# A change to a kernel

A Trainium2 kernel in Tile for eight cores. Each change is traced through the code before it is run; then its result is given, and at the end why.

## The reference

~~~python
import numpy as np
import jax
import jax.numpy as jnp
def _softmax(x, axis=-1):
    return jax.nn.softmax(x, axis=axis)
def _gelu(x):
    return jax.nn.gelu(x, approximate=True)
def _silu(x):
    return jax.nn.silu(x)
def _sigmoid(x):
    return jax.nn.sigmoid(x)
def _layernorm(x, axis=-1, eps=1e-5):
    m = jnp.mean(x, axis=axis, keepdims=True)
    v = jnp.var(x, axis=axis, keepdims=True)
    return (x - m) / jnp.sqrt(v + eps)
def _scatter_add(tgt, idx, src, axis=0):
    return tgt.at[idx].add(src)
def _segment_sum(src, seg, n):
    return jax.ops.segment_sum(src, seg, n)
kernel_name = 'mk_adj_preln_d2_adj_512_ac8174'
def setup_float32(seed: int = 0):
    np.random.seed(seed)
    _w = jnp.asarray
    def _rec_inputs():
        import jax
        import jax.numpy as jnp
        _gk = jax.random.key(0)
        x = -0.0002928 + 1 * jax.random.normal(jax.random.fold_in(_gk, 1), (3327, 512), jnp.float32)
        _a = jax.random.bernoulli(jax.random.fold_in(_gk, 2), 0.00961827, (3327, 3327))
        _a = jnp.logical_or(_a, jnp.eye(3327, dtype=bool))
        _af = _a.astype(jnp.float32)
        adj = _af
        return x, adj
    x, adj = _rec_inputs()
    def _L0_gnn_setup():
        import jax, jax.numpy as jnp
        import numpy as np
        N = 8192
        F_IN = 512
        F_OUT = 512
        DENSITY = 0.01
        key = jax.random.key(0)
        k_x, k_adj, k_w, k_b = jax.random.split(key, 4)
        input_features = jax.random.normal(k_x, (N, F_IN), dtype=jnp.float32)
        adj = (jax.random.uniform(k_adj, (N, N)) < DENSITY).astype(jnp.float32)
        idx = jnp.arange(N)
        adj = adj.at[idx, idx].set(1.0)
        W = jax.random.normal(k_w, (F_IN, F_OUT), dtype=jnp.float32) / np.sqrt(F_IN)
        b = jax.random.normal(k_b, (F_OUT,), dtype=jnp.float32) * 0.01
        return {'input_features': input_features, 'adj': adj, 'W': W, 'b': b}
    _L0_gnn_all = _L0_gnn_setup()
    _L0_gnn_in = {k: v for k, v in _L0_gnn_all.items() if k in ('W', 'b', )}
    del _L0_gnn_all
    def _L1_gnn_setup():
        import jax, jax.numpy as jnp
        import numpy as np
        N_HEADS = 4
        N_HIDDEN = 512
        SLOPE = 0.01
        NEG = -1000000000.0
        key = jax.random.key(0)
        k1, k2, k3, k4 = jax.random.split(key, 4)
        N, F_IN = (8192, 512)
        h = jax.random.normal(k1, (N, F_IN), dtype=jnp.float32)
        W = jax.random.normal(k2, (F_IN, N_HIDDEN * N_HEADS), dtype=jnp.float32) * 0.05
        a = jax.random.normal(k3, (N_HEADS, 2 * N_HIDDEN, 1), dtype=jnp.float32) * 0.05
        adj_mat = jnp.where(jax.random.uniform(k4, (N, N)) < 0.01, 0.0, NEG).astype(jnp.float32)
        return {'h': h, 'adj_mat': adj_mat, 'W': W, 'a': a}
    _L1_gnn_all = _L1_gnn_setup()
    _L1_gnn_in = {k: v for k, v in _L1_gnn_all.items() if k in ('W', 'a', )}
    del _L1_gnn_all
    return {
        "x": x,
        "adj": adj,
        "L0_gnn_W": _L0_gnn_in["W"],
        "L0_gnn_b": _L0_gnn_in["b"],
        "L1_gnn_W": _L1_gnn_in["W"],
        "L1_gnn_a": _L1_gnn_in["a"],
    }
def reference_float32(x, adj, L0_gnn_W, L0_gnn_b, L1_gnn_W, L1_gnn_a):
    import jax
    import jax.numpy as jnp
    def _L0_gnn_ref(input_features, adj, W, b):
        import jax, jax.numpy as jnp
        import numpy as np
        N = 8192
        F_IN = 512
        F_OUT = 512
        DENSITY = 0.01
        A = (adj != 0).astype(input_features.dtype)
        hidden = input_features @ W + b
        deg = jnp.sum(A, axis=0)
        return A @ hidden / deg[:, None]
    def _L1_gnn_ref(h, adj_mat, W, a):
        import jax, jax.numpy as jnp
        import numpy as np
        N_HEADS = 4
        N_HIDDEN = 512
        SLOPE = 0.01
        NEG = -1000000000.0
        N = h.shape[0]
        ht = (h @ W).reshape(N, N_HEADS, N_HIDDEN).transpose(1, 0, 2)
        a_src = a[:, :N_HIDDEN, 0]
        a_dst = a[:, N_HIDDEN:, 0]
        src = jnp.einsum('hnd,hd->hn', ht, a_src)
        dst = jnp.einsum('hnd,hd->hn', ht, a_dst)
        e = jax.nn.leaky_relu(src[:, :, None] + dst[:, None, :], SLOPE) + adj_mat[None]
        att = jax.nn.softmax(e, axis=-1)
        h_prime = jnp.einsum('hij,hjd->hid', att, ht)
        return h_prime.mean(axis=0)
    h = jnp.maximum(_layernorm(x, axis=-1), 0.0)
    x = x + _L0_gnn_ref(h, adj, L0_gnn_W, L0_gnn_b)
    h = jnp.maximum(_layernorm(x, axis=-1), 0.0)
    x = x + _L1_gnn_ref(h, adj, L1_gnn_W, L1_gnn_a)
    return x
_drawn_inputs = setup_float32
def setup_float32(seed=0):
    import zlib
    import numpy as np
    out = dict(_drawn_inputs(seed))
    spreads = {}
    factors = {'L0_gnn_b': 6.089, 'L1_gnn_a': 5.031}
    for name, (base, spread) in spreads.items():
        noise = np.random.default_rng([zlib.crc32(name.encode()), seed]).standard_normal(out[name].shape)
        drawn = base * np.exp(spread * noise) if base else spread * noise
        out[name] = jnp.asarray(drawn.astype(out[name].dtype))
    for name, factor in factors.items():
        out[name] = (out[name] * factor).astype(out[name].dtype)
    return out
def setup_inputs():
    return {k: jnp.asarray(v).astype(jnp.bfloat16) for k, v in setup_float32(0).items()}
def reference(**inputs):
    out = reference_float32(**{k: v.astype(jnp.float32) for k, v in inputs.items()})
    return jax.tree.map(lambda v: v.astype(jnp.bfloat16), out)
~~~

## The kernel

This version passes the check below.

~~~python
import concourse.bass as bass
import concourse.tile as tile
from concourse import mybir
from concourse.libnrt import (
    PhysicalAddress,
    get_dma_mask_from_physical,
    logical_to_physical_core_id,
)
N = 3327
F = 512
NP = 3328
NT = 26
LI = 416
H = 4
DUP = 3296
FP = mybir.dt.float32
BF = mybir.dt.bfloat16
ALU = mybir.AluOpType
ACT = mybir.ActivationFunctionType
AX = mybir.AxisListType
ET = mybir.EngineType
GROUP = [list(range(8))]
PS = [128, 128, 128, 32]
RCLAMP = 1.1420073898156842e26
EPS = 1e-5
def input_shard_spec():
    return {}
def isl(t):
    return slice(128 * t, 128 * t + PS[t])
def kernel(tc, ins, outs):
    nc = tc.nc
    x, adj = ins["x"], ins["adj"]
    W0, b0 = ins["L0_gnn_W"], ins["L0_gnn_b"]
    W1, a1 = ins["L1_gnn_W"], ins["L1_gnn_a"]
    out = outs[0]
    pid = nc.partition_id()
    lrow = nc.s_assert_within(
        3072 + 32 * pid - (pid + 1) // 8, 3072, 3295,
        skip_runtime_bounds_check_because="pid is in range(8)",
    )
    with (
        tc.sbuf_pool(name="sb", bufs=1) as sb,
        tc.sbuf_pool(name="wk", bufs=2) as wk,
        tc.psum_pool(name="pa", bufs=4) as pa,
        tc.psum_pool(name="pb", bufs=4) as pb,
        tc.manual_schedule(engines={ET.PE, ET.DVE, ET.Activation, ET.Pool, ET.SP}),
    ):
        ident = sb.tile([128, 128], BF, name="ident")
        misc = sb.tile([128, 12, F], BF, name="misc")
        xo, w0, wsl = misc[:, 0:4, :], misc[:, 4:8, :], misc[:, 8:12, :]
        s1 = misc[:].rearrange("p t f -> p (t f)")[:, 0 : 13 * LI].rearrange(
            "p (j i) -> p j i", i=LI
        )
        adjn = sb.tile([128, 4, NP], BF, name="adjn")
        ptb = adjn[:].rearrange("p t n -> p (t n)")[:, 0 : NT * LI].rearrange(
            "p (j i) -> p j i", i=LI
        )
        adjp = sb.tile([128, 4, 256], BF, name="adjp")
        xall = sb.tile([128, NT, F], BF, name="xall")
        b2 = sb.tile([2, F], BF, name="b2")
        w1 = sb.tile([128, 4, 2048], BF, name="w1")
        asl = sb.tile([128, F], BF, name="asl")
        at = sb.tile([128, NT, LI], BF, name="at")
        ea = sb.tile([128, NT, LI], BF, name="ea")
        degp = sb.tile([128, NT], FP, name="degp")
        degm = sb.tile([128, 8, 3], FP, name="degm")
        degl = sb.tile([32, 8], FP, name="degl")
        rdeg = sb.tile([128, 4], FP, name="rdeg")
        h1all = sb.tile([128, NT, F], BF, name="h1all")
        waown = sb.tile([128, 4], FP, name="waown")
        waall = sb.tile([128, 8, 4], FP, name="waall")
        wab = sb.tile([128, 4, 8], BF, name="wab")
        wad = sb.tile([128, 4, 8], BF, name="wad")
        wsb = sb.tile([128, 4, H, 128], BF, name="wsb")
        x1 = sb.tile([128, 4, F], FP, name="x1")
        h1 = sb.tile([128, 4, F], BF, name="h1")
        aggT = sb.tile([128, 4, LI], BF, name="aggT")
        hT = sb.tile([128, 4, LI], BF, name="hT")
        downt = sb.tile([128, 4, H], FP, name="downt")
        dall = sb.tile([128, NT, H], FP, name="dall")
        vv = sb.tile([128, H, NT], FP, name="vv")
        vp = sb.tile([128, H, NT], FP, name="vp")
        rr = sb.tile([128, H, LI], BF, name="rr")
        mask = sb.tile([128, 1], FP, name="mask")
        nhalf = sb.tile([128, 4], FP, name="nhalf")
        ones4 = sb.tile([128, 1], BF, name="ones4")
        ones1 = sb.tile([128, 1], BF, name="ones1")
        outo = sb.tile([128, 4, F], BF, name="outo")
        outl = sb.tile([32, 8, F], BF, name="outl")
        mvx = sb.tile([128, 4, 2], FP, name="mvx")
        rsx = sb.tile([128, 4], FP, name="rsx")
        nmx = sb.tile([128, 4], FP, name="nmx")
        rsa = sb.tile([128, 4, 4], FP, name="rsa")
        hl = sb.tile([128, 4, 2], BF, name="hl")
        hlT = sb.tile([2, LI], BF, name="hlT")
        rsf = sb.tile([128, 4], FP, name="rsf")
        def load_adj(c0, c1):
            c1a = min(c1, DUP)
            nc.sync.dma_start(
                out=adjn[:, 0:3, c0:c1a],
                in_=adj[bass.ds(384 * pid, 384), c0:c1a].rearrange("(t p) c -> p t c", p=128),
            )
            nc.sync.dma_start(out=adjn[0:32, 3, c0:c1a], in_=adj[bass.ds(lrow, 32), c0:c1a])
        nc.sync.dma_start(
            out=xo[:, 0:3, :],
            in_=x[bass.ds(384 * pid, 384), :].rearrange("(t p) f -> p t f", p=128),
        )
        nc.sync.dma_start(out=xo[0:32, 3, :], in_=x[bass.ds(lrow, 32), :])
        load_adj(0, 768)
        load_adj(768, 2048)
        load_adj(2048, NP)
        nc.sync.dma_start(
            out=adjn[:, 0:3, DUP:NP],
            in_=adj[bass.ds(384 * pid, 384), DUP - 1 : N].rearrange("(t p) c -> p t c", p=128),
        )
        nc.sync.dma_start(
            out=adjn[0:32, 3, DUP:NP], in_=adj[bass.ds(lrow, 32), DUP - 1 : N]
        )
        def load_weights():
            nc.gpsimd.dma_start(out=b2[:], in_=b0[:].unsqueeze(0).to_broadcast([2, F]))
            nc.gpsimd.dma_start(out=w0, in_=W0[:, :].rearrange("(k p) f -> p k f", p=128))
            nc.gpsimd.dma_start(
                out=wsl,
                in_=W1[:, bass.ds((pid // 2) * 512, 512)].rearrange("(k p) f -> p k f", p=128),
            )
            af = a1[:, :, :].rearrange("h c o -> (h c o)")
            nc.gpsimd.dma_start(
                out=asl[:], in_=af[bass.ds(pid * 512, 512)].unsqueeze(0).to_broadcast([128, F])
            )
            nc.gpsimd.dma_start(out=w1[:], in_=W1[:, :].rearrange("(k p) f -> p k f", p=128))
        nc.vector.memset(adjn[32:64, 3, :], 0.0)
        nc.vector.memset(adjn[64:128, 3, :], 0.0)
        nc.vector.memset(ident[:], 1.0)
        nc.vector.memset(mask[:], 1.0)
        nc.vector.memset(nhalf[:], -0.5)
        nc.vector.memset(ones4[:], 4.0)
        nc.vector.memset(ones1[:], 1.0)
        nc.vector.memset(rsf[:], 0.0)
        nc.gpsimd.affine_select(
            out=ident[:], in_=ident[:], compare_op=ALU.is_equal, fill=0.0, base=0,
            pattern=[[-1, 128]], channel_multiplier=1,
        )
        nc.gpsimd.affine_select(
            out=mask[:], in_=mask[:], compare_op=ALU.not_equal, fill=0.0, base=-112,
            pattern=[[0, 1]], channel_multiplier=1,
        )
        def adj_T(jp):
            ps = pb.tile([128, 2, LI], BF, name="pt", tag="pb")
            for jj in range(2):
                jt = 2 * jp + jj
                for t in range(4):
                    p = PS[t]
                    if jt < 24:
                        src = adjn[:, t, 128 * jt : 128 * jt + 128]
                    else:
                        src = adjp[:, t, 128 * (jt - 24) : 128 * (jt - 23)]
                    nc.tensor.matmul(
                        ps[:, jj, isl(t)], lhsT=src, rhs=ident[:, :p],
                        is_transpose=True, start=True, stop=True,
                    )
            return ps
        def adj_evac(jp, ps, raw):
            if raw:
                nc.vector.tensor_copy(ea[:, 2 * jp : 2 * jp + 2, :], ps[:])
                src = ea[:, 2 * jp : 2 * jp + 2, :]
            else:
                src = ps
            for jj in range(2):
                jt = 2 * jp + jj
                nc.vector.tensor_scalar(
                    out=at[:, jt, :], in0=src[:, jj, :], scalar1=0.0, scalar2=0.0,
                    op0=ALU.not_equal, op1=ALU.add, accum_out=degp[:, jt : jt + 1],
                )
            if not raw:
                nc.scalar.activation(ea[:, 2 * jp : 2 * jp + 2, :], ps[:], ACT.Exp)
        acc = [None] * 4
        for t in (0, 3, 1, 2):
            acc[t] = pa.tile([128, 4, PS[t]], FP, name="acc", tag="pa")
        def mm(jt, t):
            for k in range(4):
                nc.tensor.matmul(
                    acc[t][:, k, :], lhsT=xall[:, jt, 128 * k : 128 * k + 128],
                    rhs=at[:, jt, isl(t)], start=(jt == 0 and k == 0),
                    stop=(jt == 25 and k == 3), skip_group_check=True,
                )
        nc.vector.memset(mvx[:], 1.0)
        st4 = wk.tile([128, 4, 6], FP, name="st4")
        for t in range(4):
            p = PS[t]
            nc.vector.bn_stats(out=st4[:p, t, :], in_=xo[:p, t, :])
        for t in range(4):
            p = PS[t]
            nc.vector.bn_aggr(out=mvx[:p, t, :], in_=st4[:p, t, :])
        ve4 = wk.tile([128, 4], FP, name="ve4")
        nc.vector.tensor_scalar_add(ve4[:], mvx[:, :, 1], EPS)
        nc.vector.tensor_scalar_mul(nmx[:], mvx[:, :, 0], -1.0)
        nc.gpsimd.tensor_tensor(out=rsx[:], in0=ve4[:], in1=nhalf[:], op=ALU.pow)
        nc.gpsimd.tensor_tensor(out=nmx[:], in0=nmx[:], in1=rsx[:], op=ALU.mult)
        def norm(t):
            p = PS[t]
            nc.scalar.activation(
                h1[:p, t, :], xo[:p, t, :], ACT.Relu,
                bias=nmx[:p, t : t + 1], scale=rsx[:p, t : t + 1],
            )
        collective_outs = [xall[:], h1all[:], waall[:], degm[:], degl[:], dall[:]]
        with tc.collective(replica_groups=GROUP, shared_outs=collective_outs, sems=11) as cc:
            s_wa, s_deg, s_h0, s_h1, s_h2, s_h3, s_d = cc.sems[0:7]
            s_x = cc.sems[7:11]
            def bcast(o, i, sem, **kw):
                return cc.remote_dma_broadcast_einops(o, i, remote_sem=sem, **kw)
            def bcast_rows(big, mine, t, sem):
                if t == 3:
                    inc = 0
                    for u in range(2):
                        inc += bcast(
                            big[:, 24 + u, :], mine[16 * u : 16 * u + 16, 3, :],
                            sem, repeat="R p f -> S (R p) f",
                        )
                    cc.wait_inc(sem, inc, acquire=[big[:, 24:26, :]])
                else:
                    dst = big[:, 0:24, :].rearrange("p (r t) f -> p r t f", r=8)[:, :, t, :]
                    inc = bcast(dst, mine[:, t, :], sem, repeat="R p f -> S p R f")
                    cc.wait_inc(sem, inc, acquire=[dst])
            junk = outo[:].rearrange("p t f -> p (t f)")
            def row_part(n, t):
                c0, c1 = ((0, 768), (768, 2048), (2048, DUP), (DUP + 1, NP))[n]
                nc.vector.tensor_scalar(
                    out=junk[:, 0 : c1 - c0], in0=adjn[:, t, c0:c1], scalar1=0.0,
                    scalar2=0.0, op0=ALU.not_equal, op1=ALU.add,
                    accum_out=rsa[:, t, n : n + 1],
                )
            RAW = (1, 4, 7)
            G0 = [3 * r for r in range(8)]
            JR = [3 * r + 1 for r in range(8)] + [3 * r + 2 for r in range(8)] + [24, 25]
            for jp in range(13):
                ps = adj_T(jp)
                if jp == 11:
                    for jt in G0[:4]:
                        for t in range(4):
                            mm(jt, t)
                adj_evac(jp, ps, jp in RAW)
                if jp == 0:
                    norm(0)
                    bcast_rows(xall, h1, 0, s_x[0])
                    norm(1)
                    bcast_rows(xall, h1, 1, s_x[1])
                if jp == 2:
                    norm(2)
                    norm(3)
                    bcast_rows(xall, h1, 2, s_x[2])
                    bcast_rows(xall, h1, 3, s_x[3])
                    for t in range(4):
                        nc.gpsimd.tensor_copy(
                            adjp[:, t, :].rearrange("p (u r q) -> p u r q", u=2, q=16),
                            adjn[:, t, 3072:3328].rearrange("p (r u q) -> p u r q", u=2, q=16),
                        )
                    load_weights()
            nc.vector.tensor_scalar_mul(at[:, 24, :], at[:, 24, :], mask[:])
            for jp in RAW:
                nc.scalar.activation(
                    ea[:, 2 * jp : 2 * jp + 2, :], ea[:, 2 * jp : 2 * jp + 2, :], ACT.Exp
                )
            inc = bcast(degm[:], degp[:, 0:24], s_deg, rearrange="R p (S t) -> S p R t")
            for u in range(2):
                inc += bcast(
                    degl[16 * u : 16 * u + 16, :].unsqueeze(2),
                    degp[:, 24 + u : 25 + u], s_deg, rearrange="R (S p) c -> S p R c",
                )
            cc.wait_inc(s_deg, inc, acquire=[degm[:], degl[:]])
            for t in range(4):
                for n in range(4):
                    row_part(n, t)
            nc.vector.tensor_scalar_mul(ea[:, 24, :], ea[:, 24, :], mask[:])
            nc.vector.tensor_reduce(out=rsf[:], in_=rsa[:], axis=AX.X, op=ALU.add)
            nc.vector.tensor_copy(hl[:, :, 0], rsf[:])
            nc.vector.tensor_tensor(
                out=hl[:, :, 1], in0=rsf[:], in1=hl[:, :, 0], op=ALU.subtract
            )
            for k in range(4):
                nc.vector.scalar_tensor_tensor(
                    out=outo[:, k, :], in0=wsl[:, k, :], scalar=1.0, in1=asl[:],
                    op0=ALU.mult, op1=ALU.mult, accum_out=waown[:, k : k + 1],
                )
            inc = bcast(waall[:], waown[:], s_wa, repeat="R p f -> S p R f")
            cc.wait_inc(s_wa, inc, acquire=[waall[:]])
            for jt in G0[4:]:
                for t in range(4):
                    mm(jt, t)
            dg = wk.tile([128, 4], FP, name="dg")
            nc.vector.tensor_reduce(
                out=dg[:, 0:3], in_=degm[:].rearrange("p r t -> p t r"), axis=AX.X, op=ALU.add
            )
            nc.vector.tensor_reduce(out=dg[0:32, 3:4], in_=degl[:], axis=AX.X, op=ALU.add)
            nc.vector.reciprocal(rdeg[:, 0:3], dg[:, 0:3])
            nc.vector.reciprocal(rdeg[0:32, 3:4], dg[0:32, 3:4])
            def fin(t, a=0, b=18):
                for jt in JR[a:b]:
                    mm(jt, t)
                if b == 18:
                    nc.scalar.copy(aggT[:, :, isl(t)], acc[t][:, :, :])
            def bias_rows():
                hp = pb.tile([2, LI], BF, name="hp", tag="pb")
                for t in range(4):
                    p = PS[t]
                    nc.tensor.transpose(hp[:, isl(t)], hl[:p, t, :], ident[:p, :p])
                nc.vector.tensor_copy(hlT[:], hp[:])
            lnb = {}
            def lin0_mm(t):
                p = PS[t]
                ps = pb.tile([128, F], FP, name="pw", tag="pb")
                for k in range(4):
                    nc.tensor.matmul(
                        ps[:p], lhsT=aggT[:, k, isl(t)], rhs=w0[:, k, :],
                        start=(k == 0), stop=False,
                    )
                nc.tensor.matmul(ps[:p], lhsT=hlT[:, isl(t)], rhs=b2[:], start=False, stop=True)
                return ps
            def lin0_ln(t, ps):
                p = PS[t]
                nc.vector.scalar_tensor_tensor(
                    out=x1[:p, t, :], in0=ps[:p], scalar=rdeg[:p, t : t + 1],
                    in1=xo[:p, t, :], op0=ALU.mult, op1=ALU.add,
                )
                st = wk.tile([128, 6], FP, name="st")
                mv = wk.tile([128, 2], FP, name="mv")
                ve = wk.tile([128, 1], FP, name="ve1")
                rs = wk.tile([128, 1], FP, name=f"rs1{t}")
                nm = wk.tile([128, 1], FP, name=f"nm1{t}")
                nc.vector.bn_stats(out=st[:p], in_=x1[:p, t, :])
                nc.vector.bn_aggr(out=mv[:p], in_=st[:p])
                nc.vector.tensor_scalar_add(ve[:p], mv[:p, 1:2], EPS)
                nc.gpsimd.tensor_tensor(out=rs[:p], in0=ve[:p], in1=nhalf[:p, 0:1], op=ALU.pow)
                nc.vector.tensor_scalar_mul(nm[:p], mv[:p, 0:1], -1.0)
                nc.gpsimd.tensor_tensor(out=nm[:p], in0=nm[:p], in1=rs[:p], op=ALU.mult)
                lnb[t] = (rs, nm)
            def lin0_out(t):
                p = PS[t]
                rs, nm = lnb[t]
                nc.scalar.activation(
                    h1[:p, t, :], x1[:p, t, :], ACT.Relu, bias=nm[:p], scale=rs[:p]
                )
            def lin0_send(t):
                bcast_rows(h1all, h1, t, [s_h0, s_h1, s_h2, s_h3][t])
            def wa_prep():
                nc.vector.tensor_copy(wab[:], waall[:].rearrange("p r k -> p k r"))
                wdst = waall[:].rearrange("p (h s) k -> p k h s", s=2)
                nc.vector.tensor_copy(wad[:, :, 0:4], wdst[:, :, :, 1])
                wlo = wk.tile([128, 4, 4], FP, name="wlo")
                nc.vector.tensor_tensor(
                    out=wlo[:], in0=wdst[:, :, :, 1], in1=wad[:, :, 0:4], op=ALU.subtract
                )
                nc.vector.tensor_copy(wad[:, :, 4:8], wlo[:])
                for h in range(H):
                    nc.gpsimd.tensor_copy(
                        wsb[:, :, h, :],
                        wab[:, :, 2 * h : 2 * h + 1].to_broadcast([128, 4, 128]),
                    )
            def proj(t):
                p = PS[t]
                ps = pb.tile([128, 4, 128], BF, name="tp", tag="pb")
                for k in range(4):
                    nc.tensor.transpose(
                        ps[:, k, :p], h1[:p, t, 128 * k : 128 * k + 128], ident[:p, :p]
                    )
                nc.scalar.copy(hT[:, :, isl(t)], ps[:, :, :p])
            def proj_d(t):
                p = PS[t]
                dp = pb.tile([128, 8], FP, name="dp", tag="pb")
                for k in range(4):
                    nc.tensor.matmul(
                        dp[:p], lhsT=hT[:, k, isl(t)], rhs=wad[:, k, :],
                        start=(k == 0), stop=(k == 3),
                    )
                dlo = wk.tile([128, 4], FP, name="dlo")
                nc.vector.tensor_copy(dlo[:p], dp[:p, 4:8])
                nc.vector.tensor_tensor(
                    out=downt[:p, t, :], in0=dp[:p, 0:4], in1=dlo[:p], op=ALU.add
                )
            sps = []
            def sproj(h, t):
                for k in range(4):
                    nc.tensor.matmul(
                        sps[h][:, isl(t)], lhsT=wsb[:, k, h, :], rhs=hT[:, k, isl(t)],
                        start=(k == 0), stop=(k == 3),
                    )
            def d_bcast():
                inc = bcast(
                    dall[:, 0:24, :].rearrange("p (r t) h -> p r (t h)", r=8),
                    downt[:, 0:3, :].rearrange("p t h -> p (t h)"),
                    s_d, repeat="R p f -> S p R f",
                )
                for u in range(2):
                    inc += bcast(
                        dall[:, 24 + u, :], downt[16 * u : 16 * u + 16, 3, :],
                        s_d, repeat="R p f -> S (R p) f",
                    )
                cc.wait_inc(s_d, inc, acquire=[dall[:]])
            bias_rows()
            fin(0)
            fin(1, 0, 3)
            ps0 = lin0_mm(0)
            lin0_ln(0, ps0)
            wa_prep()
            fin(1, 3, 18)
            lin0_out(0)
            lin0_send(0)
            fin(3)
            ps1 = lin0_mm(1)
            lin0_ln(1, ps1)
            ps3 = lin0_mm(3)
            lin0_ln(3, ps3)
            proj(0)
            lin0_out(1)
            lin0_send(1)
            sps += [pa.tile([128, LI], FP, name="sp", tag="pa") for _ in range(2)]
            fin(2)
            lin0_out(3)
            lin0_send(3)
            proj(1)
            proj_d(0)
            ps2 = lin0_mm(2)
            lin0_ln(2, ps2)
            proj(3)
            proj_d(1)
            proj_d(3)
            for h in range(2):
                for t in (0, 1, 3):
                    sproj(h, t)
            lin0_out(2)
            sps += [pa.tile([128, LI], FP, name="sp", tag="pa") for _ in range(2)]
            for h in (2, 3):
                for t in (0, 1, 3):
                    sproj(h, t)
            proj(2)
            proj_d(2)
            d_bcast()
            lin0_send(2)
        dm = wk.tile([128, 4], BF, name="dm")
        nc.vector.tensor_reduce(
            out=dm[:], in_=dall[:].rearrange("p t h -> p h t"), axis=AX.X, op=ALU.max
        )
        sproj(0, 2)
        sproj(1, 2)
        dbp = pb.tile([128, H, 128], FP, name="dbp", tag="pb")
        for h in range(H):
            nc.tensor.matmul(
                dbp[:, h, :], lhsT=dm[:, h : h + 1].to_broadcast([128, 128]), rhs=ident[:],
                start=True, stop=True,
            )
        sproj(2, 2)
        sproj(3, 2)
        dmx = wk.tile([128, 4], FP, name="dmx")
        dz = wk.tile([128, 4], FP, name="dz")
        dd = wk.tile([128, H, NT], FP, name="dd")
        def factors(a, b):
            nc.vector.tensor_reduce(out=dmx[:, a:b], in_=dbp[:, a:b, :], axis=AX.X, op=ALU.max)
            nc.vector.tensor_scalar_mul(dz[:, a:b], dmx[:, a:b], 0.99)
            nc.vector.tensor_tensor(
                out=dd[:, a:b, :], in0=dall[:, :, a:b].rearrange("p t h -> p h t"),
                in1=dmx[:, a:b].unsqueeze(2).to_broadcast([128, b - a, NT]), op=ALU.subtract,
            )
            for h in range(a, b):
                nc.scalar.activation(
                    rr[:, h, :], sps[h][:], ACT.Exp, bias=dz[:, h : h + 1], scale=0.99
                )
            nc.scalar.activation(vv[:, a:b, :], dd[:, a:b, :], ACT.Exp)
            nc.scalar.activation(vp[:, a:b, :], dd[:, a:b, :], ACT.Exp, scale=0.01)
        def clamp(h):
            nc.vector.tensor_scalar_min(rr[:, h, :], rr[:, h, :], RCLAMP)
        factors(0, 1)
        clamp(0)
        def p_lin(h, pt, j0):
            for jt in (j0, j0 + 1):
                nc.vector.tensor_scalar(
                    out=pt[:, jt, :], in0=rr[:, h, :], scalar1=vv[:, h, jt : jt + 1],
                    scalar2=vp[:, h, jt : jt + 1], op0=ALU.mult, op1=ALU.max,
                )
        def p_adj(pt, j0):
            nc.vector.tensor_tensor(
                out=pt[:, j0 : j0 + 2, :], in0=pt[:, j0 : j0 + 2, :],
                in1=ea[:, j0 : j0 + 2, :], op=ALU.mult,
            )
        def pgen(h):
            pt = at if h % 2 == 0 else ptb
            p_lin(h, pt, 0)
            for j0 in range(0, NT, 2):
                if j0 + 2 < NT:
                    p_lin(h, pt, j0 + 2)
                p_adj(pt, j0)
            return pt
        def tree(pt):
            nc.vector.tensor_tensor(out=s1, in0=pt[:, 0:13], in1=pt[:, 13:26], op=ALU.add)
            nc.vector.tensor_tensor(
                out=s1[:, 0:6], in0=s1[:, 0:6], in1=s1[:, 6:12], op=ALU.add
            )
            nc.vector.tensor_tensor(
                out=s1[:, 0:3], in0=s1[:, 0:3], in1=s1[:, 3:6], op=ALU.add
            )
        def den():
            dn = pa.tile([128, 4], FP, name="dn", tag="pa")
            rden = wk.tile([128, 4], FP, name="rden")
            for t in range(4):
                p = PS[t]
                for n, kk in enumerate((0, 1, 2, 12)):
                    nc.tensor.matmul(
                        dn[:p, t : t + 1], lhsT=s1[:, kk, isl(t)], rhs=ones4[:],
                        start=(n == 0), stop=(n == 3),
                    )
            nc.vector.reciprocal(rden[:, 0:3], dn[:, 0:3])
            nc.vector.reciprocal(rden[0:32, 3:4], dn[0:32, 3:4])
            return rden
        def wout_mm(h, t, gt):
            p = PS[t]
            ps = pb.tile([128, F], FP, name="po", tag="pb")
            for k in range(4):
                nc.tensor.matmul(
                    ps[:p], lhsT=gt[:, k, isl(t)], rhs=w1[:, k, 512 * h : 512 * h + 512],
                    start=(k == 0), stop=(k == 3),
                )
            return ps
        def wout_add(h, t, ps, rden):
            p = PS[t]
            dst = outo if h == H - 1 else x1
            nc.vector.scalar_tensor_tensor(
                out=dst[:p, t, :], in0=ps[:p], scalar=rden[:p, t : t + 1],
                in1=x1[:p, t, :], op0=ALU.mult, op1=ALU.add,
            )
        def main_ft(pt, k, gt):
            ps = pa.tile([128, LI], FP, name="pg", tag="pa")
            for jt in range(NT):
                nc.tensor.matmul(
                    ps[:], lhsT=h1all[:, jt, 128 * k : 128 * k + 128],
                    rhs=pt[:, jt, :], start=(jt == 0), stop=(jt == NT - 1),
                )
            nc.scalar.copy(gt[:, k, :], ps[:])
        def mm1(ps, pt, jt, k, c0, c1):
            nc.tensor.matmul(
                ps, lhsT=h1all[:, jt, 128 * k : 128 * k + 128], rhs=pt[:, jt, c0:c1],
                start=(jt == JO[0]), stop=(jt == JO[-1]),
            )
        JO = [3 * r + t for t in (0, 1) for r in range(8)] + [24, 25] + [
            3 * r + 2 for r in range(8)
        ]
        JP = [a for r in range(8) for a in (3 * r, 3 * r + 1)] + [24, 25] + [
            3 * r + 2 for r in range(8)
        ]
        def main_jt(h, pt, extra):
            gt = wk.tile([128, 4, LI], BF, name="gt")
            pgs = [pa.tile([128, LI], FP, name="pg", tag="pa") for _ in range(4)]
            for i in range(0, NT, 2):
                a, b = JP[i], JP[i + 1]
                sl = slice(a, b + 1, b - a)
                for jt in (a, b):
                    nc.vector.tensor_scalar(
                        out=pt[:, jt, :], in0=rr[:, h, :], scalar1=vv[:, h, jt : jt + 1],
                        scalar2=vp[:, h, jt : jt + 1], op0=ALU.mult, op1=ALU.max,
                    )
                extra(i)
                nc.vector.tensor_tensor(
                    out=pt[:, sl, :], in0=pt[:, sl, :], in1=ea[:, sl, :], op=ALU.mult
                )
                if i < 20:
                    for jt in (a, b):
                        for k in range(4):
                            nc.tensor.matmul(
                                pgs[k][:], lhsT=h1all[:, jt, 128 * k : 128 * k + 128],
                                rhs=pt[:, jt, :], start=(i == 0 and jt == a), stop=False,
                            )
            for k in range(4):
                for jt in JP[20:]:
                    nc.tensor.matmul(
                        pgs[k][:], lhsT=h1all[:, jt, 128 * k : 128 * k + 128],
                        rhs=pt[:, jt, :], start=False, stop=(jt == JP[-1]),
                    )
                nc.scalar.copy(gt[:, k, :], pgs[k][:])
            return gt
        def ex0(i):
            if i == 2:
                factors(1, 4)
            if i in (6, 8, 10):
                clamp(i // 2 - 2)
        g0 = main_jt(0, at, ex0)
        g1 = main_jt(1, ptb, lambda i: None)
        tree(at)
        p2 = pgen(2)
        rden = den()
        pss = [wout_mm(0, t, g0) for t in range(4)]
        for t in range(4):
            wout_add(0, t, pss[t], rden)
        tree(ptb)
        g2 = wk.tile([128, 4, LI], BF, name="gt")
        for k in range(3):
            main_ft(p2, k, g2)
        p3 = pgen(3)
        rden = den()
        pss = [wout_mm(1, t, g1) for t in range(4)]
        for t in range(4):
            wout_add(1, t, pss[t], rden)
        main_ft(p2, 3, g2)
        tree(p2)
        tree_done = den()
        g3 = wk.tile([128, 4, LI], BF, name="gt")
        def piece(t, a, b):
            ps = pcs[t]
            for k in range(a, b):
                for jt in range(NT):
                    nc.tensor.matmul(
                        ps[:, k, :], lhsT=h1all[:, jt, 128 * k : 128 * k + 128],
                        rhs=p3[:, jt, isl(t)], start=(jt == 0), stop=(jt == NT - 1),
                    )
            if b == 4:
                nc.scalar.copy(g3[:, :, isl(t)], ps[:])
        pcs = {}
        pcs[0] = pa.tile([128, 4, 128], FP, name="pp", tag="pa")
        piece(0, 0, 2)
        for t in range(4):
            ps = wout_mm(2, t, g2)
            wout_add(2, t, ps, tree_done)
        tree(p3)
        piece(0, 2, 4)
        rden = den()
        for t in range(4):
            if t < 3:
                pcs[t + 1] = pa.tile([128, 4, PS[t + 1]], FP, name="pp", tag="pa")
                piece(t + 1, 0, 1 if t < 2 else 4)
            ps = wout_mm(3, t, g3)
            wout_add(3, t, ps, rden)
            if t < 2:
                piece(t + 1, 1, 4)
        with tc.collective(
            replica_groups=GROUP, shared_outs=[xall[:, 0:24, :], outl[:]], sems=4
        ) as cc:
            for arm in tc.SwitchCoreId([ET.Pool, ET.SP]):
                rank = arm.logical % 8
                node = arm.node_id_4
                root_l = arm.logical - rank
                root = logical_to_physical_core_id(root_l, node, trn_type="TRN2")
                if rank == 0:
                    inc = 0
                    for r in range(1, 8):
                        me = logical_to_physical_core_id(root_l + r, node, trn_type="TRN2")
                        inc += bin(get_dma_mask_from_physical(me, root)).count("1")
                    cc.wait_entry_barrier(synchronizes=[xall[:, 0:24, :], outl[:]])
                    o3 = out[0:3072, :].rearrange("(r t p) f -> p r t f", p=128, t=3)
                    for t in range(3):
                        got = xall[:, 8 * t : 8 * t + 8, :]
                        nc.sync.dma_start(out=o3[:, 0, t], in_=outo[:, t, :])
                        cc.wait_inc(cc.sems[t], inc, acquire=[got])
                        nc.sync.dma_start(out=o3[:, 1:8, t], in_=got[:, 1:8, :])
                    nc.sync.dma_start(out=out[3072:3104, :], in_=outo[0:32, 3, :])
                    cc.wait_inc(cc.sems[3], inc, acquire=[outl[:]])
                    nc.sync.dma_start(
                        out=out[3104:3296, :].rearrange("(r p) f -> p r f", p=32),
                        in_=outl[:, 1:7, :],
                    )
                    nc.sync.dma_start(out=out[3296:3327, :], in_=outl[1:32, 7, :])
                else:
                    tgt = PhysicalAddress.from_phys(root, node_id=node)
                    how = dict(
                        pid=tgt.pnc, routing_id=tgt.rid,
                        dma_engine_mask=get_dma_mask_from_physical(arm.pa.phys, root),
                    )
                    for t in range(3):
                        cc.remote_dma(
                            xall[:, 8 * t + rank, :], outo[:, t, :], remote_sem=cc.sems[t], **how
                        )
                    cc.remote_dma(outl[:, rank, :], outo[0:32, 3, :], remote_sem=cc.sems[3], **how)
~~~

## The check

Each version is built for the chip and then run in the instruction-level simulator with its race detector on. The run must end, and the outputs must be finite and agree with the reference within bounds. A version can fail by a data race, a semaphore race, a deadlock, NaN or inf, wrong values, a read of memory that it has not written, or a refusal by the build. The simulator fills memory that was never written with NaN and refuses most reads of bytes that still belong to an earlier tile. Tile gives a tile its slot at its first write; tiles of one tag take their slots in the order in which the code first writes them, while other ready work may be reordered; a deadlock over slots is found when the kernel is built.

## Change 1, to the kernel above

~~~diff
--- before.py
+++ after.py
@@ -90,7 +90,6 @@
         mvx = sb.tile([128, 4, 2], FP, name="mvx")
         rsx = sb.tile([128, 4], FP, name="rsx")
         nmx = sb.tile([128, 4], FP, name="nmx")
-        rsa = sb.tile([128, 4, 4], FP, name="rsa")
         hl = sb.tile([128, 4, 2], BF, name="hl")
         hlT = sb.tile([2, LI], BF, name="hlT")
         rsf = sb.tile([128, 4], FP, name="rsf")
@@ -175,13 +174,24 @@
                 nc.scalar.activation(ea[:, 2 * jp : 2 * jp + 2, :], ps[:], ACT.Exp)
         acc = [None] * 4
         for t in (0, 3, 1, 2):
-            acc[t] = pa.tile([128, 4, PS[t]], FP, name="acc", tag="pa")
+            w = 132 if t == 3 else 512
+            full = pa.tile([128, w], FP, name="acc", tag="pa")
+            acc[t] = full[:, 0 : 4 * PS[t]].rearrange("p (k i) -> p k i", k=4)
+            if t == 3:
+                rsp = full[:, 128:132]
         def mm(jt, t):
             for k in range(4):
                 nc.tensor.matmul(
                     acc[t][:, k, :], lhsT=xall[:, jt, 128 * k : 128 * k + 128],
-                    rhs=at[:, jt, isl(t)], start=(jt == 0 and k == 0),
+                    rhs=at[:, jt, isl(t)], start=(jt == 0 and k == 0 and t != 3),
                     stop=(jt == 25 and k == 3), skip_group_check=True,
+                )
+        def rowsum(jt):
+            for t in range(4):
+                p = PS[t]
+                nc.tensor.matmul(
+                    rsp[:p, t : t + 1], lhsT=at[:, jt, isl(t)], rhs=ones1[:],
+                    start=(jt == 0 and t == 0), stop=(jt == NT - 1), skip_group_check=True,
                 )
         nc.vector.memset(mvx[:], 1.0)
         st4 = wk.tile([128, 4, 6], FP, name="st4")
@@ -221,19 +231,15 @@
                     dst = big[:, 0:24, :].rearrange("p (r t) f -> p r t f", r=8)[:, :, t, :]
                     inc = bcast(dst, mine[:, t, :], sem, repeat="R p f -> S p R f")
                     cc.wait_inc(sem, inc, acquire=[dst])
-            junk = outo[:].rearrange("p t f -> p (t f)")
-            def row_part(n, t):
-                c0, c1 = ((0, 768), (768, 2048), (2048, DUP), (DUP + 1, NP))[n]
-                nc.vector.tensor_scalar(
-                    out=junk[:, 0 : c1 - c0], in0=adjn[:, t, c0:c1], scalar1=0.0,
-                    scalar2=0.0, op0=ALU.not_equal, op1=ALU.add,
-                    accum_out=rsa[:, t, n : n + 1],
-                )
             RAW = (1, 4, 7)
             G0 = [3 * r for r in range(8)]
             JR = [3 * r + 1 for r in range(8)] + [3 * r + 2 for r in range(8)] + [24, 25]
             for jp in range(13):
                 ps = adj_T(jp)
+                if jp in (5, 8, 11):
+                    a, b = {5: (0, 8), 8: (8, 14), 11: (14, 20)}[jp]
+                    for jt in range(a, b):
+                        rowsum(jt)
                 if jp == 11:
                     for jt in G0[:4]:
                         for t in range(4):
@@ -267,11 +273,14 @@
                     degp[:, 24 + u : 25 + u], s_deg, rearrange="R (S p) c -> S p R c",
                 )
             cc.wait_inc(s_deg, inc, acquire=[degm[:], degl[:]])
-            for t in range(4):
-                for n in range(4):
-                    row_part(n, t)
             nc.vector.tensor_scalar_mul(ea[:, 24, :], ea[:, 24, :], mask[:])
-            nc.vector.tensor_reduce(out=rsf[:], in_=rsa[:], axis=AX.X, op=ALU.add)
+            for jt in G0[4:]:
+                for t in range(4):
+                    mm(jt, t)
+            for jt in range(20, NT):
+                rowsum(jt)
+            nc.vector.tensor_copy(rsf[:, 0:3], rsp[:, 0:3])
+            nc.vector.tensor_copy(rsf[0:32, 3:4], rsp[0:32, 3:4])
             nc.vector.tensor_copy(hl[:, :, 0], rsf[:])
             nc.vector.tensor_tensor(
                 out=hl[:, :, 1], in0=rsf[:], in1=hl[:, :, 0], op=ALU.subtract
@@ -283,9 +292,6 @@
                 )
             inc = bcast(waall[:], waown[:], s_wa, repeat="R p f -> S p R f")
             cc.wait_inc(s_wa, inc, acquire=[waall[:]])
-            for jt in G0[4:]:
-                for t in range(4):
-                    mm(jt, t)
             dg = wk.tile([128, 4], FP, name="dg")
             nc.vector.tensor_reduce(
                 out=dg[:, 0:3], in_=degm[:].rearrange("p r t -> p t r"), axis=AX.X, op=ALU.add
@@ -395,8 +401,8 @@
                         s_d, repeat="R p f -> S (R p) f",
                     )
                 cc.wait_inc(s_d, inc, acquire=[dall[:]])
+            fin(0)
             bias_rows()
-            fin(0)
             fin(1, 0, 3)
             ps0 = lin0_mm(0)
             lin0_ln(0, ps0)
@@ -480,25 +486,21 @@
                 out=pt[:, j0 : j0 + 2, :], in0=pt[:, j0 : j0 + 2, :],
                 in1=ea[:, j0 : j0 + 2, :], op=ALU.mult,
             )
-        def pgen(h):
+        def pgen(h, extra=lambda j: None):
             pt = at if h % 2 == 0 else ptb
             p_lin(h, pt, 0)
             for j0 in range(0, NT, 2):
                 if j0 + 2 < NT:
                     p_lin(h, pt, j0 + 2)
                 p_adj(pt, j0)
+                extra(j0)
             return pt
-        def tree(pt):
-            nc.vector.tensor_tensor(out=s1, in0=pt[:, 0:13], in1=pt[:, 13:26], op=ALU.add)
-            nc.vector.tensor_tensor(
-                out=s1[:, 0:6], in0=s1[:, 0:6], in1=s1[:, 6:12], op=ALU.add
-            )
-            nc.vector.tensor_tensor(
-                out=s1[:, 0:3], in0=s1[:, 0:3], in1=s1[:, 3:6], op=ALU.add
-            )
-        def den():
-            dn = pa.tile([128, 4], FP, name="dn", tag="pa")
-            rden = wk.tile([128, 4], FP, name="rden")
+        def tree(pt, eng):
+            eng.tensor_tensor(out=s1, in0=pt[:, 0:13], in1=pt[:, 13:26], op=ALU.add)
+            eng.tensor_tensor(out=s1[:, 0:6], in0=s1[:, 0:6], in1=s1[:, 6:12], op=ALU.add)
+            eng.tensor_tensor(out=s1[:, 0:3], in0=s1[:, 0:3], in1=s1[:, 3:6], op=ALU.add)
+        def den_mm(pool, tag):
+            dn = pool.tile([128, 4], FP, name="dn", tag=tag)
             for t in range(4):
                 p = PS[t]
                 for n, kk in enumerate((0, 1, 2, 12)):
@@ -506,6 +508,9 @@
                         dn[:p, t : t + 1], lhsT=s1[:, kk, isl(t)], rhs=ones4[:],
                         start=(n == 0), stop=(n == 3),
                     )
+            return dn
+        def den_inv(dn):
+            rden = wk.tile([128, 4], FP, name="rden")
             nc.vector.reciprocal(rden[:, 0:3], dn[:, 0:3])
             nc.vector.reciprocal(rden[0:32, 3:4], dn[0:32, 3:4])
             return rden
@@ -544,21 +549,33 @@
         JP = [a for r in range(8) for a in (3 * r, 3 * r + 1)] + [24, 25] + [
             3 * r + 2 for r in range(8)
         ]
-        def main_jt(h, pt, extra):
+        def main_jt(h, pt, extra, extra_pe=lambda i: None):
             gt = wk.tile([128, 4, LI], BF, name="gt")
             pgs = [pa.tile([128, LI], FP, name="pg", tag="pa") for _ in range(4)]
+            def lin(i):
+                for jt in JP[i : i + 2]:
+                    nc.vector.tensor_scalar(
+                        out=pt[:, jt, :], in0=rr[:, h, :], scalar1=vv[:, h, jt : jt + 1],
+                        scalar2=vp[:, h, jt : jt + 1], op0=ALU.mult, op1=ALU.max,
+                    )
+            lin(0)
             for i in range(0, NT, 2):
                 a, b = JP[i], JP[i + 1]
                 sl = slice(a, b + 1, b - a)
-                for jt in (a, b):
-                    nc.vector.tensor_scalar(
-                        out=pt[:, jt, :], in0=rr[:, h, :], scalar1=vv[:, h, jt : jt + 1],
-                        scalar2=vp[:, h, jt : jt + 1], op0=ALU.mult, op1=ALU.max,
+                if i == 0:
+                    for jt in (a, b):
+                        nc.vector.tensor_tensor(
+                            out=pt[:, jt, :], in0=pt[:, jt, :], in1=ea[:, jt, :], op=ALU.mult
+                        )
+                    lin(2)
+                else:
+                    if i + 2 < NT:
+                        lin(i + 2)
+                    nc.vector.tensor_tensor(
+                        out=pt[:, sl, :], in0=pt[:, sl, :], in1=ea[:, sl, :], op=ALU.mult
                     )
                 extra(i)
-                nc.vector.tensor_tensor(
-                    out=pt[:, sl, :], in0=pt[:, sl, :], in1=ea[:, sl, :], op=ALU.mult
-                )
+                extra_pe(i)
                 if i < 20:
                     for jt in (a, b):
                         for k in range(4):
@@ -575,30 +592,36 @@
                 nc.scalar.copy(gt[:, k, :], pgs[k][:])
             return gt
         def ex0(i):
-            if i == 2:
+            if i == 10:
                 factors(1, 4)
-            if i in (6, 8, 10):
-                clamp(i // 2 - 2)
+            if i in (16, 18, 20):
+                clamp(i // 2 - 7)
+        dns = {}
+        def pe1(i):
+            if i == 18:
+                dns[0] = den_mm(pb, "pb")
         g0 = main_jt(0, at, ex0)
-        g1 = main_jt(1, ptb, lambda i: None)
-        tree(at)
+        tree(at, nc.gpsimd)
+        g1 = main_jt(1, ptb, lambda i: None, pe1)
         p2 = pgen(2)
-        rden = den()
+        tree(ptb, nc.gpsimd)
+        rden = den_inv(dns[0])
         pss = [wout_mm(0, t, g0) for t in range(4)]
-        for t in range(4):
-            wout_add(0, t, pss[t], rden)
-        tree(ptb)
+        def adds0(j):
+            if j == 8:
+                for t in range(4):
+                    wout_add(0, t, pss[t], rden)
         g2 = wk.tile([128, 4, LI], BF, name="gt")
-        for k in range(3):
-            main_ft(p2, k, g2)
-        p3 = pgen(3)
-        rden = den()
+        main_ft(p2, 0, g2)
+        p3 = pgen(3, adds0)
+        tree(p2, nc.gpsimd)
+        main_ft(p2, 1, g2)
+        rden = den_inv(den_mm(pa, "pa"))
         pss = [wout_mm(1, t, g1) for t in range(4)]
         for t in range(4):
             wout_add(1, t, pss[t], rden)
+        main_ft(p2, 2, g2)
         main_ft(p2, 3, g2)
-        tree(p2)
-        tree_done = den()
         g3 = wk.tile([128, 4, LI], BF, name="gt")
         def piece(t, a, b):
             ps = pcs[t]
@@ -613,19 +636,20 @@
         pcs = {}
         pcs[0] = pa.tile([128, 4, 128], FP, name="pp", tag="pa")
         piece(0, 0, 2)
+        rden = den_inv(den_mm(pa, "pa"))
+        tree(p3, nc.vector)
         for t in range(4):
             ps = wout_mm(2, t, g2)
-            wout_add(2, t, ps, tree_done)
-        tree(p3)
+            wout_add(2, t, ps, rden)
         piece(0, 2, 4)
-        rden = den()
+        rden = den_inv(den_mm(pa, "pa"))
         for t in range(4):
             if t < 3:
                 pcs[t + 1] = pa.tile([128, 4, PS[t + 1]], FP, name="pp", tag="pa")
-                piece(t + 1, 0, 1 if t < 2 else 4)
+                piece(t + 1, 0, 1)
             ps = wout_mm(3, t, g3)
             wout_add(3, t, ps, rden)
-            if t < 2:
+            if t < 3:
                 piece(t + 1, 1, 4)
         with tc.collective(
             replica_groups=GROUP, shared_outs=[xall[:, 0:24, :], outl[:]], sems=4
~~~

### Trace

1. The hunks, in diff order.
 - `rsa` goes.
 - The `acc` tiles become slices of `full`; for t=3 this is [128,132] fp32 = 528 bytes, with `rsp` in columns 128:132. `mm` drops its start for t=3, and `rowsum` is new.
 - `row_part` and `junk` go. `rowsum` runs at jp 5, 8, 11 and after the loop, and `rsf` is copied from `rsp`. The G0[4:] matmuls move up.
 - `fin(0)` precedes `bias_rows()`.
 - `pgen` takes a hook, `tree` takes an engine, and `den` splits into `den_mm` and `den_inv`.
 - `main_jt` computes `lin` a pair ahead and takes a PE hook. `ex0` moves to i=10 and 16/18/20.
 - The head sequence is reordered: three trees on Pool, and head 0's `dn` in tag pb.
 - The tail moves `tree(p3)` and the piece splits.

2. Does dropping the start on acc[3] leave stale bits? The first PE write there is rowsum(0), t=0, at jp=5: `start=(jt == 0 and t == 0)`, output [128,1], all four quadrants. The Trainium skill's PSUM page says such a matmul clears the bits of the whole 2 KiB bank over the quadrants written. Columns 129, 130, 131 then overwrite on their first write and add afterwards. mm(0,3), issued at jp=11, finds columns 0..127 clear, overwrites them, and later jt add. PE matmuls complete in program order, per the tensor page, and no later start intervenes. Closed by that single start.

3. Are the rowsum operands ready? At jp=5, evacs 0..4 have written jt 0..9, and jt 0..7 are read. At jp=8, 0..15 are written and 8..13 are read. At jp=11, 0..21 are written and 14..19 are read. Tiles 20..25 are read after the loop and after `at[:, 24, :]` is multiplied by `mask`. The duplicate column 3296 = 3072 + 32*7 lands at u=0, partition 112, which `base=-112` zeroes. The sum therefore drops the duplicate just as the removed ranges (2048,DUP),(DUP+1,NP) did. `ones1` is memset to 1.0 in bf16. The values agree.

4. Who writes `rsf` and `hl`? `rsf` is memset to 0; the copies then write [:,0:3] and [0:32,3:4], matching t=3's 32 output rows. All of `rsf` is defined before `hl` reads it. Could VectorE's `rsp` read collide with PE in that bank? The neighbours on PE are mm(·,0) of fin(0), in another bank; the next acc[3] write is fin(3). Tile serializes two engines on one bank within a tensor. Closed.

5. Slots of tag pa: does the new first-write order (acc[3], 0, 1, 2) block `sp`? The first two `sp` tiles are written in sproj after fin(0), fin(1), fin(3) and fin(2), so every acc reader precedes them. In main_jt(0), pgs[1] needs an `sp` slot whose reader is now factors(1,4) at i=10. PE stalls, yet DVE steps i=0..10 (`lin`, multiply by `ea`) need nothing from PE, and ACT's Exps wait only on DVE and earlier PE work. It is slow, not cyclic.

6. Does the lookahead cover every pair? lin(0) comes first; i=0 issues lin(2); i=2 issues lin(4); i=22 issues lin(24); i=24 issues none. Each multiply follows its own `lin`. Clamps: 16//2-7=1, then 2, 3, all before main_jt(1) reads `rr` head 1.

7. Tag pb: `dn` of head 0 is written at i=18 of main_jt(1). `dbp` has by then been read in factors(1,4). The four `po` tiles of head 0 need `dn` freed by `den_inv(dns[0])`, which sits on DVE after pgen(2) and needs no `po`. The next four need adds0 at j=8 of pgen(3), which needs only pss and rden. When adds0 runs, `rden` and `pss` are still head 0's. No cycle.

8. Pool trees: operands are SBUF, which GpSimd may touch. The in-place adds of `s1` stay on the same partitions, so each core reads what it wrote itself. Rewrites of `at` by pgen(2) and `ptb` by pgen(3) come later in code and are ordered after the tree reads by the tracked dependencies. xo, w0 and wsl under `s1` have had their last reads in the first collective block.

9. Does each denominator read its own head's `s1`? There is one `s1` buffer. In code order:
 - `tree(at, nc.gpsimd)`: s1 = head 0. pe1(18) runs `den_mm(pb, "pb")`: head 0. Good.
 - `p2 = pgen(2)`, then `tree(ptb, nc.gpsimd)`: s1 = head 1.
 - `rden = den_inv(dns[0])`, head 0's adds through adds0.
 - `p3 = pgen(3, adds0)`, then `tree(p2, nc.gpsimd)`: s1 = head 2. No read of s1 stands between this and tree(ptb).
 - `main_ft(p2, 1, g2)`, then `rden = den_inv(den_mm(pa, "pa"))`: reads s1, now head 2.
 - `wout_mm(1, t, g1)` and `wout_add(1, t, pss[t], rden)`: head 1's numerator over head 2's denominator.
 The next `den_mm` again reads head 2, for head 2, and after tree(p3, nc.vector) the last reads head 3. Head 1's sum is overwritten unread.

10. Could that ordering be a race rather than a value fault? Dependencies follow traced order: `den_mm` is traced after tree(p2), so it waits for that tree. The stale choice is deterministic. Is it small? Each head has its own `rr`, `vv` and `vp`, from its own src, dst and maximum; `a` is scaled by 5.031, and `RCLAMP` at 1e26 shows how wide `rr` can range. The per-row ratio of denominators is far from 1. Head 1 is a quarter of the mean, so x1 and the output move visibly. Non-finite is unlikely: `rr` is clamped and the head-2 denominators are positive sums including `vp` terms.

11. Tail: tree(p3) follows head 2's `den_mm`, and piece(3,1,4) now ends with b=4, so its g3 copy happens before wout_mm(3,3). g3's slot needs g1's reads, which are earlier. These close.

12. The PSUM sharing, slots and engines hold on these lines. The one fault is certain on every schedule: head 1 is divided by head 2's row sums. The run should end with finite but wrong outputs.

Verdict before the run: it gives wrong values (chance of passing: 4 in 100).

### Result

The version gave wrong values.

~~~text
AssertionError: relative error 1.805451e+04 > 2e-2
assert 18054.507112649404 < 0.02
~~~

## Trying a fix

Step 9 found this fault. The relative error 1.805451e+04, against the bound 2e-2, fits head 1's numerators multiplied by the reciprocal of head 2's sums. The matmuls reading head 1's `s1` must be traced before `tree(p2, nc.gpsimd)`; only `den_inv` may remain later.

~~~diff
--- before.py
+++ after.py
@@ -615,7 +615,8 @@
         main_ft(p2, 0, g2)
         p3 = pgen(3, adds0)
+        dns[1] = den_mm(pa, "pa")
         tree(p2, nc.gpsimd)
         main_ft(p2, 1, g2)
-        rden = den_inv(den_mm(pa, "pa"))
+        rden = den_inv(dns[1])
         pss = [wout_mm(1, t, g1) for t in range(4)]
         for t in range(4):
~~~

The matmuls into `dns[1]` now read head 1's `s1`, and the Pool tree of `p2` waits for those reads. The new tile takes one of four `pa` slots, with `den_inv(dns[1])` needing no later `pa` tile, so no cycle appears. `adds0` still sees head 0's `rden`. The remaining risk is a second numerical fault, perhaps in the row sums sharing `acc[3]`'s bank, hidden behind the large error. Chance of passing: 88 in 100.

The patched version passed the check.

The pass confirms that head 1's sums have to be read before `tree(p2, nc.gpsimd)`, and that the shared `acc[3]` bank gives right row sums; the patched version was not run on a chip. The patch cures the fault. TensorE now meets head 1's `den_mm`, with its wait for `tree(ptb, nc.gpsimd)`, before `main_ft(p2, 1, g2)`, and the tree of `p2` waits for those matmuls. No other place needs mending.

## Why change 1 failed

The deciding rule is Tile's: dependencies follow the order in which instructions are written, so a read of `s1` gets the last tree written before it, without any race. Before the change, each `den()` stood between its own head's tree and the next one, so the single buffer was enough. A chip would be harmed too: the wrong divisor is the program's ordered dataflow, not a checker rule.

The trace in hindsight. The forecast before the first run was right. Step 9 decided it, by listing the writes of `s1` against the `den_mm` reads; step 10 rightly made it an ordered value fault and not a race.

The order that step 5 gives, acc[3], 0, 1, 2, holds because `rowsum` writes acc[3] at jp=5, before `mm(jt, t)` writes the others at jp=11.

Step 10's "far from 1" was an estimate; the size of the error bears it out. That the failing version ran to its end fits steps 5 and 7, which found no cycle, and the finite error fits step 10. The pass of the patched version bears out step 2's account of the single start and step 12's that this was the one fault.

To carry over. When a write or a read of one reused scratch buffer is moved, list every write and read of that buffer in code order and check that each result is consumed before the next write.
